# A change to a kernel

A Trainium2 kernel in raw Bass. Each change is traced through the code before it is run; then its result is given, and at the end why.

## The inputs

The reference program's inputs, by name, type and shape:

~~~text
x: float32 [3125, 256]
src: int32 [50000]
dst: int32 [50000]
L0_gnn_W1: float32 [256, 128]
L0_gnn_b1: float32 [128]
L0_gnn_W2: float32 [128, 256]
L0_gnn_b2: float32 [256]
L0_ffn_Wr: float32 [256, 8]
L0_ffn_br: float32 [8]
L0_ffn_W1: float32 [8, 256, 512]
L0_ffn_b1: float32 [8, 512]
L0_ffn_W2: float32 [8, 512, 256]
L0_ffn_b2: float32 [8, 256]
L0_ffn_gamma: float32 [256]
L0_ffn_beta: float32 [256]
L1_gnn_W: float32 [256, 256]
L1_gnn_att_src: float32 [4, 64]
L1_gnn_att_dst: float32 [4, 64]
L1_gnn_bias: float32 [256]
L1_ffn_gate_w: float32 [256, 8]
L1_ffn_gate_b: float32 [8]
L1_ffn_W1: float32 [8, 256, 512]
L1_ffn_b1: float32 [8, 512]
L1_ffn_W2: float32 [8, 512, 256]
L1_ffn_b2: float32 [8, 256]
~~~

## The kernel

This version passes the check below. Parts that the changes do not touch are left out, as marked.

~~~python
from contextlib import ExitStack
import concourse.bass as bass
from concourse import mybir
ALU = mybir.AluOpType
ACT = mybir.ActivationFunctionType
AX = mybir.AxisListType
F32 = mybir.dt.float32
BF16 = mybir.dt.bfloat16
F16 = mybir.dt.float16
I32 = mybir.dt.int32
P = 128
N, D = 3125, 256
# ... lines 13 to 15 left out
TAIL = N - (NB - 1) * P
NPAD = NB * P
GB = 5
NG = NB // GB
ET = -(-E // P)
EC = -(-ET // P)
CHK = 8
STEPS = 416
EPS = 1e-5
NE = 8
FF = 512
FC = FF // P
CH = [4] * (NB // 4) + [NB % 4]
C0 = [4 * c for c in range(len(CH))]
UN = 2 * len(CH)
DOUBLE = (8, 10, 12)
SECOND = []
for v in range(NB):
    first_left = sum(len(x) for x in SECOND)
    SECOND.append([] if v < 6 else list(range(first_left, first_left + (2 if v in DOUBLE else 1))))
LEFT = range(SECOND[-1][-1] + 1, NB)
HEADS = 4
HC = D // HEADS
ROW = D + 2 * HEADS
TU = 4
GU = -(-ET // TU)
VG = -(-(N + GU) // P)
BT = 16
BU = BT // TU
# ... lines 45 to 50 stand in the diff
CMPW = 8
assert STEPS == ET + VG - 1 and STEPS % (2 * CHK) == 0 and VG * P == CMPW * STEPS and RING % BT == 0
BIG = 1e38
SLOPE = 0.2
TJ = (2 * N + NE * (P - 1)) // P
GRP = 8
CUT = 26
XBUF = 12
XROW = D + NE
YBUF = 4
OUTR = NPAD + P
assert TJ % GRP == 0
FAR = 65536.0
CAP = float(-(-N * 5 // (4 * NE)))
assert NB == NG * GB
UE = 256
UT = -(-E // UE)
UG = 8
GRPS = -(-UT // UG)
VB = -(-(N + GRPS) // P)
PADROW = VB * P - GRPS
WIN = 16
WN = VB * P // WIN
HOT = 3
PER = 4 * HOT
WK = -(-(UT + WN) // PER) * PER
KW = NB * WIN
ABLK = NB * P
MEMW = 53200
# ... lines 80 to 82 left out
class Chain:
    def __init__(self, eng, sem):
        self.eng, self.sem, self.n, self.i, self.per = eng, sem, 0, None, 0
    def value(self):
        return self.n if self.i is None else self.i * self.per + self.n
    def mark(self, ins):
        self.n += 1
        return ins.then_inc(self.sem, 1)
    def link(self, ins):
        self.mark(ins)
        self.eng.wait_ge(self.sem, self.value())
# ... lines 94 to 99 left out
def build(nc, a, out):
    with ExitStack() as ctx:
        mem = ctx.enter_context(nc.sbuf_tensor("mem", [P, MEMW], F32))
        place = [0]
        def sb(name, shape, dt=F32, at=None):
            if at is not None:
                place[0] = at
            size = 1
            for n in shape[1:]:
                size *= n
            words = -(-size * mybir.dt.size(dt) // 4)
            ap = mem[0:shape[0], place[0]:place[0] + words]
            place[0] += words
            assert place[0] <= MEMW, (name, place[0])
            if dt != F32:
                ap = ap.bitcast(dt)[:, 0:size]
            names = ["a", "b", "c", "d"][:len(shape) - 1]
            return ap if len(names) == 1 else ap.rearrange("p (" + " ".join(names) + ") -> p " + " ".join(names), **dict(zip(names, shape[1:])))
# ... lines 118 to 128 left out
        tcol = sb("tcol", [P, EC])
        ones1 = sb("ones1", [P, 2], BF16)
        identX = sb("identX", [P, P + 1])
        ident = identX[:, 1:P + 1]
# ... lines 133 to 191 left out
        PV = sb("PV", [P, 2])
        tlo2 = sb("tlo2", [P, 2])
        thi2 = sb("thi2", [P, 2])
        tc2 = sb("tc2", [P, 2])
        tc2m = sb("tc2m", [P, 2])
        tcI = sb("tcI", [P, 2], I32)
        tcS = sb("tcS", [P, 2], I32)
        tcM = sb("tcM", [P, 2], I32)
        tcO = sb("tcO", [P, 2])
        DMC = sb("DMC", [P, 3])
        TDI = sb("TDI", [P, NB], I32)
        TDF = sb("TDF", [P, NB])
        DV = sb("DV", [P, NB])
        CNT = sb("CNT", [P, NB])
        RP = sb("RP", [P, NB + 1])
        SH1 = sb("SH1", [P, P])
        SH2 = sb("SH2", [P, P])
        ROWS = sb("ROWS", [P, NB, UE], I32)
        LT = sb("LT", [P, GB, UE])
        XL = sb("XL", [P, NB, D])
        XTL = sb("XTL", [P, 2, NPAD])
        W1 = sb("W1", [P, 2, HID])
        statsL = sb("statsL", [P, NB, 6])
        mvL = sb("mvL", [P, NB, 2])
        lowL = sb("lowL", [P, NB])
        assert place[0] <= second - NB * 3 * HID // 2 - NB * HID - NB, place[0]
        rstdL = sb("rstdL", [P, NB], at=second - NB * 3 * HID // 2 - NB * HID - NB)
        H1 = sb("H1", [P, NB, HID])
        KEYF = sb("KEYF", [P, WK, 2], at=keyAt)
# ... lines 221 to 226 stand in the diff
        DLOC = sb("DLOC", [P, STEPS])
        RG2 = sb("RG2", [P, STEPS], I32, at=row())
        LFT = sb("LFT", [P, STEPS], BF16)
        NFR = sb("NFR", [P, EC, P], BF16)
        ADE = sb("ADE", [P, STEPS, HEADS])
        SEL = sb("SEL", [P, TU, P // TU, HEADS], BF16)
        FLG = sb("FLG", [BU * HEADS, 2, TU * P + 1], BF16)
        SCF = sb("SCF", [BU * HEADS, TU * P])
        MX = sb("MX", [BU * HEADS, TU * P])
        AS = sb("AS", [P, 2, BT * HEADS])
        ZZ = sb("ZZ", [P, 2, BT * HEADS])
        biasbc = sb("biasbc", [P, D])
        ZS = sb("ZS", [P, NB, HEADS])
        DMV = sb("DMV", [P, 2, VG])
        NLV = sb("NLV", [P, VG])
        NFV = sb("NFV", [VG, P + 1])
        FL0 = sb("FL0", [VG, 2])
        ringAt = row()
        shared = sb("shared", [P, 8192], at=ringAt)
        XTF = sb("XTF", [P, NB * ROW])
        XT = XTF[:, 0:2 * NPAD].rearrange("p (k n) -> p k n", k=2)
        XN = sb("XN", [P, NB, D])
        W1E = shared[:, 0:2048].rearrange("p (a b c) -> p a b c", a=2, b=2)
        W2E = shared[:, 2048:4096].rearrange("p (a b c) -> p a b c", a=2, b=FC)
        HT = shared[:, 4096:8192].rearrange("p (a b c) -> p a b c", a=2, b=FC)
        afterRing = place[0]
        ring = sb("ring", [P, RING, ROW], at=ringAt)
        ringW = ring.rearrange("p r n -> p (r n)")
        ADR = sb("ADR", [P, EC, P, HEADS], at=ringAt + 56 * ROW)
        ADX = sb("ADX", [P, EC, HEADS, P])
        KEEP = sb("KEEP", [P, EC, P])
        ADF = sb("ADF", [P, EC, ROW])
        assert place[0] <= afterRing
        CVA = sb("CVA", [P, NB, 2, P], at=ringAt)
        LV = sb("LV", [P, HEADS, VG])
        FAC = sb("FAC", [P, HEADS, VG])
        SV = sb("SV", [VG, 2, HEADS, P])
        EN = sb("EN", [VG, 2, HEADS])
        CI = sb("CI", [VG, 2, HEADS])
        E12 = sb("E12", [P, 2, NB, HEADS])
        LF = sb("LF", [P, NB, HEADS])
        DEN = sb("DEN", [P, NB, HEADS])
        shift = sb("shift", [P, NB])
        assert place[0] <= ringAt + 8192
        SI = sb("SI", [P, EC, P], I32, at=late)
        DI = sb("DI", [P, EC, P], I32)
        SF = sb("SF", [P, EC, P])
        DF = sb("DF", [P, EC, P])
        S = sb("S", [P, EC, STEPS])
        LFR = sb("LFR", [P, EC, P], BF16)
        iotaK = sb("iotaK", [P, STEPS])
        BLK = sb("BLK", [P, STEPS])
        WIB = sb("WIB", [P, STEPS], I32)
        EPI = sb("EPI", [P, EC], I32)
        ENI = sb("ENI", [P, EC], I32)
        ELI = sb("ELI", [P, EC], I32)
        EPV = sb("EPV", [P, EC], I32)
        EPU = sb("EPU", [P, 1], I32)
# ... lines 285 to 290 stand in the diff
        CGE = sb("CGE", [P, VG * P], BF16, at=ringAt)
        CEQ = sb("CEQ", [P, VG * P], BF16)
        CEN = sb("CEN", [P, VG * P], BF16)
        assert place[0] <= ringAt + NB * ROW
        H = sb("H", [P, NB, ROW], at=afterRing)
        HN = H[:, :, 0:D]
        OH = sb("OH", [P, 2, CHK, P])
        ohAt = place[0] - 2 * CHK * P
        end = place[0]
        b1rows = sb("b1rows", [NE, FF], at=ohAt)
        b2rows = sb("b2rows", [NE, D])
        WG = sb("WG", [P, 2, ROW])
        attbc = sb("attbc", [P, 2, D])
        assert place[0] <= end
        WA = sb("WA", [P, 2, D], at=ohAt)
        stats = sb("stats", [P, NB, 6], at=end)
        mv = sb("mv", [P, NB, 2])
        rstd = sb("rstd", [P, NB])
        biasT = sb("biasT", [P, NE * FC])
        biasS = sb("biasS", [P, 2 * FC])
        msum = sb("msum", [P, 2, len(CH)])
        mean = sb("mean", [P, 2])
        Wr = sb("Wr", [P, 2, NE])
        brbc = sb("brbc", [P, NE])
        rt = sb("rt", [P, 8, NE])
        rs = sb("rs", [P, 16])
        topi = sb("topi", [P, NE], mybir.dt.uint32)
        topf = sb("topf", [P, NE])
        sel = sb("sel", [NE, 3])
# ... lines 320 to 383 left out
        ps = ctx.enter_context(nc.psum_tensor("ps", [P, 8, 512], F32))
# ... lines 385 to 411 left out
        dve_op = sem("dve_op")
# ... lines 413 to 454 left out
        plan_ready = sem("plan_ready")
        plan_ps = sem("plan_ps")
# ... lines 457 to 475 left out
        st_out = sem("st_out")
# ... lines 477 to 519 left out
        def _(sp):
# ... lines 521 to 544 left out
            for g in range(NG):
                if g < NG - 1:
                    sp.dma_start(X[:, g * GB:(g + 1) * GB, :], a["x"][g * GB * P:(g + 1) * GB * P, :].rearrange("(b p) d -> p b d", p=P)).then_inc(x_in[g], 16)
                else:
                    sp.dma_start(X[:, g * GB:NB - 1, :], a["x"][g * GB * P:(NB - 1) * P, :].rearrange("(b p) d -> p b d", p=P)).then_inc(x_in[g], 16)
                    sp.dma_start(X[0:TAIL, NB - 1, :], a["x"][(NB - 1) * P:N, :]).then_inc(x_in[g], 16)
# ... lines 551 to 580 left out
            taken = [sp.alloc_register(f"taken{k}") for k in range(2)]
            sp.load(taken, topi[0:1, 0:2])
            for k in range(2):
                e = sp.snap(taken[k], min_val=0, max_val=NE - 1)
# ... lines 585 to 601 left out
            sp.wait_ge(st_out, STEPS + 1)
            sp.dma_start(W2A[0], ff1["W2"][:, 0:P, :].rearrange("e p d -> p e d")).then_inc(experts_in, 16)
            for c in range(len(CH)):
                sp.wait_ge(x_ready, 2 * NG + c + 1)
                if c < len(CH) - 1:
                    sp.dma_start(out[C0[c] * P:(C0[c] + CH[c]) * P, :].rearrange("(b p) d -> p b d", p=P), X[:, C0[c]:C0[c] + CH[c], :]).then_inc(out_in, 16)
                else:
                    sp.dma_start(out[C0[c] * P:N, :], X[0:TAIL, C0[c], :]).then_inc(out_in, 16)
# ... lines 610 to 620 left out
        def _(pool):
# ... lines 622 to 635 left out
            pool.iota(tcol[:, :], [[P, EC]], base=0, channel_multiplier=1, allow_small_or_imprecise_dtypes=True).then_inc(consts, 1)
# ... lines 637 to 639 left out
            pool.memset(ones1[:, :], 1.0).then_inc(consts, 1)
            pool.memset(RP[:, NB:NB + 1], float(UT * UE)).then_inc(consts, 1)
# ... lines 642 to 663 left out
            for n in range(2):
                for v in range(VB):
                    if n * VB + v >= 2:
                        pool.wait_ge(picked, n * VB + v - 1)
                    if n == 1 and v == 11:
# ... lines 669 to 674 left out
                        pool.iota(iotaK[:, :], [[1, STEPS]], base=0, channel_multiplier=0, allow_small_or_imprecise_dtypes=True).then_inc(gat_consts, 1)
# ... lines 676 to 700 left out
            for t in range(ET):
                if t % QT == 0 and t + QT - 1 + LEAD - RING >= 0:
                    pool.wait_ge(st_ps, t + QT + LEAD - RING)
# ... lines 704 to 715 left out
            for c in range(len(CH)):
                bs = slice(C0[c] + (2 if c == 0 else 0), C0[c] + CH[c])
# ... lines 718 to 748 left out
        def _(act):
# ... lines 750 to 780 left out
            def cast(part, g):
                gs = slice(g * GB, (g + 1) * GB)
# ... lines 783 to 791 left out
            regs = [act.alloc_register(f"act_w{u}") for u in range(4 * EV)]
            for i in range(WK // PER):
                if i % 2 == 0:
                    n = min(2 * EV, WK // 2 - i * EV)
                    act.load(regs[0:n], RG[64:65, i * EV:i * EV + n])
                    act.load(regs[2 * EV:2 * EV + n], RG[96:97, i * EV:i * EV + n])
                for u in range(EV):
                    bank = act.snap(regs[i % 2 * EV + u], min_val=0, max_val=6 * 512)
                    to = act.snap(regs[(2 + i % 2) * EV + u], min_val=0, max_val=(VB - 1) * ABLK + P - 2 * WIN)
# ... lines 801 to 830 left out
            def deviations(c):
                bs = slice(C0[c], C0[c] + CH[c])
# ... lines 833 to 861 left out
            for c in range(EC):
                n = min(P, STEPS - c * P)
                act.activation(ADE[:, c * P:c * P + n, :], ps[:, c, :].rearrange("p (h t) -> p t h", h=HEADS)[:, 0:n, :], ACT.Copy).then_inc(ade_ready, 1)
            pool_of = regs + [act.alloc_register(f"act_s{u}") for u in range(4 * CHK - 4 * EV)]
            step_regs = [[pool_of[(2 * i + n) * CHK:(2 * i + n + 1) * CHK] for n in range(2)] for i in range(2)]
            def fetch(q, n):
                row = (34, 96)[n]
                if q < STEPS // CHK:
                    act.load(step_regs[q % 2][n], RG2[row:row + 1, q * CHK:(q + 1) * CHK])
            def take_step(k):
                q, u = divmod(k, CHK)
# ... lines 873 to 875 left out
                bank = act.snap(step_regs[q % 2][0][u], min_val=0, max_val=3 * 512)
                to = act.snap(step_regs[q % 2][1][u], min_val=0, max_val=(VG - 1) * ROW)
                act.wait_ge(st_ps, k + 1)
                if k:
                    act.wait_ge(st_out, k)
                act.activation(Uf[:, bass.ds(to, ROW)], flat[:, bass.ds(bank, ROW)], ACT.Copy).then_inc(st_out, 1)
# ... lines 882 to 885 left out
            for b in range(NBAT):
# ... lines 887 to 890 left out
                slots = slice(b * BT % RING, b * BT % RING + BT)
# ... lines 892 to 895 left out
                for s in range(2 * CHK):
                    if s == CHK + 3:
# ... lines 898 to 903 left out
            for k in range((NBAT - 1) * BT, STEPS):
                take_step(k)
            act.wait_ge(st_ps, STEPS)
            act.activation(Uf[:, (VG - 1) * ROW:VG * ROW], ps[:, (VG - 1) % 4, 0:ROW], ACT.Copy).then_inc(st_out, 1)
# ... lines 908 to 912 left out
            for b in range(2):
                for h in range(HEADS):
                    hs = slice(h * HC, (h + 1) * HC)
                    ins = act.activation(HN[:, b, hs], HN[:, b, hs], ACT.Copy, scale=E12[:, 1, b, h:h + 1])
            ins.then_inc(self_out, 1)
            for c in range(len(CH) + 1):
                if c < len(CH):
                    bs = slice(C0[c], C0[c] + CH[c])
# ... lines 921 to 926 left out
                if c < len(CH):
                    act.wait_ge(shift_ready, c + 1)
                    for b in range(C0[c], C0[c] + CH[c]):
                        ins = act.activation(XN[:, b, :], X[:, b, :], ACT.Identity, bias=shift[:, b:b + 1], scale=rstd[:, b:b + 1])
# ... lines 931 to 938 left out
            def expert_of(j):
                return act.snap(regs[j // GRP % 2][j % GRP], min_val=0, max_val=NE - 1)
            def fetch_first(j):
                if j % GRP == 0:
                    act.load(regs[j // GRP % 2], TEI[0:1, j:j + GRP])
# ... lines 944 to 956 left out
        def _(pe):
# ... lines 958 to 961 left out
            for b in range(NB):
                for c in range(2):
                    ins = pe.matmul(ps[:, 6, b:b + 1], CMPD[:, c, b * P:(b + 1) * P], ones1[:, 0:1], start=(c == 0), stop=(c == 1))
            ins.then_inc(units_ps, 1)
            pe.wait_ge(units_ready, 3)
            for v in range(VB):
                for c in range(2):
                    pe.matmul(ps[:, 5, 32 + v:33 + v], CMPV[:, c, v * P:(v + 1) * P], ones1[:, 0:1], start=(c == 0), stop=(c == 1))
# ... lines 970 to 976 left out
            def turn_inputs(c):
# ... lines 978 to 980 left out
                for k in range(2):
                    for b in range(CH[c]):
                        ins = pe.transpose(ps[:, c % 2 * 2 + k, b * P:(b + 1) * P], XL[:, C0[c] + b, k * P:(k + 1) * P], ident[:, :])
# ... lines 984 to 1008 left out
            regs = [pe.alloc_register(f"pe_w{u}") for u in range(2 * PER)]
            front = 2 * LINE
            pe.load(regs[0:front], RG[0:1, 0:front])
            pe.load(regs[PER:PER + front], RG[32:33, 0:front])
            with pe.Fori(0, WK // PER) as i:
                for m in range(2 * HOT):
# ... lines 1015 to 1017 left out
                    for u in range(2):
                        bank = pe.snap(regs[2 * m + u], min_val=0, max_val=7 * 512)
                        clear = pe.snap(regs[PER + 2 * m + u], min_val=0, max_val=7 * 512)
# ... lines 1021 to 1027 left out
                    if m == 0:
                        pe.load(regs[front:PER], RG[0:1, bass.ds(i * PER + front, PER - front)])
                    if m == 1:
                        pe.load(regs[PER + front:2 * PER], RG[32:33, bass.ds(i * PER + front, PER - front)])
                    if m == 3:
                        pe.load(regs[0:front], RG[0:1, bass.ds(i * PER + PER, front)])
                    if m == 4:
                        pe.load(regs[PER:PER + front], RG[32:33, bass.ds(i * PER + PER, front)])
            def pick(n, v):
                pe.wait_ge(agg_sb, n * VB + v + 1)
                pe.wait_ge(pick_ready, n * VB + v + 1)
                for j in (1, 2):
# ... lines 1040 to 1046 left out
                    ends = v == min(b + 1, VB - 1)
                    if n == 0:
                        ins = pe.matmul(z, CV[:, (n * VB + v) % 2, j, :], AGG[:, (n * VB + v) % 2, :], start=(v == b), stop=ends, skip_group_check=True)
                    else:
                        ins = pe.matmul(z, AGG[:, (n * VB + v) % 2, :], CV[:, (n * VB + v) % 2, j, :], start=(v == b), stop=ends, skip_group_check=True)
                    if ends and b < NB - 1:
# ... lines 1053 to 1086 left out
            pe.wait_ge(plan_ready, 1)
            for j, marks in enumerate((CGE, CEN)):
                for v in range(VG):
                    pe.matmul(ps[:, 2, 384 + 32 * j + v:385 + 32 * j + v], marks[:, v * P:(v + 1) * P], ones1[:, 0:1], start=True, stop=True)
            for v in range(VG):
                ins = pe.matmul(ps[0:VG, 2, 256:384], hotcol[:, VG - v:2 * VG - v], CEQ[:, v * P:(v + 1) * P], start=(v == 0), stop=(v == VG - 1))
            ins.then_inc(plan_ps, 1)
            for c in range(len(CH)):
                pe.wait_ge(ln_ready, len(CH) + c + 1)
                for k in range(2):
                    if c:
                        pe.wait_ge(xt_ready, 2 * len(CH) + 2 * (c - 1) + k + 1)
                    for b in range(CH[c]):
                        ins = pe.transpose(ps[:, k, b * P:(b + 1) * P], XN[:, C0[c] + b, k * P:(k + 1) * P], ident[:, :])
                    ins.then_inc(tr_ready, 1)
            for c in range(EC):
                pe.transpose(ps[:, 6, c * P:(c + 1) * P], SF[:, c, :], ident[:, :])
# ... lines 1104 to 1110 left out
            for c in range(EC):
                pe.matmul(ps[:, 3, 0:STEPS], DF[:, c, :], S[:, c, :], start=(c == 0), stop=(c == EC - 1))
            for bank, col in ((4, tcol), (5, SLC)):
                for c in range(EC):
                    ins = pe.matmul(ps[:, bank, 0:STEPS], col[:, c:c + 1].broadcast_to([P, P]), S[:, c, :], start=(c == 0), stop=(c == EC - 1))
            ins.then_inc(plan_ps, 1)
# ... lines 1117 to 1132 left out
            def second(u):
                c, k = divmod(u, 2)
                pe.wait_ge(h_ready, (u + 1) * FC)
                if u == 1:
                    pe.wait_ge(target_ready, 1)
                if u >= 2:
                    pe.wait_ge(y_taken, u - 1)
                for b in range(CH[c]):
                    o = (4 + 2 * (u % 2)) * 512 + b * D
                    for f in range(FC):
                        ins = pe.matmul(flat[:, o:o + D], HT[:, u % 2, f, b * P:(b + 1) * P], W2E[:, k, f, :], start=(f == 0), stop=(f == FC - 1))
                ins.then_inc(y_ps, 1)
            def turn(c):
                pe.wait_ge(ln2_ready, c + 1)
                if c:
                    pe.wait_ge(h3_ready, C0[c])
                for k in range(2):
                    for b in range(CH[c]):
                        ins = pe.transpose(ps[:, 2 + k, b * P:(b + 1) * P], XN[:, C0[c] + b, k * P:(k + 1) * P], ident[:, :])
                ins.then_inc(tr2_ready, 1)
            def project_rows(c):
                pe.wait_ge(xt2_ready, 2 * c + 2)
                pe.wait_ge(wg_ready, 1)
                for b in range(CH[c]):
                    if b >= 2:
                        pe.wait_ge(h3_ready, C0[c] + b - 1)
                    for k in range(2):
                        ins = pe.matmul(ps[:, 2 + b % 2, 0:ROW], XT[:, k, (C0[c] + b) * P:(C0[c] + b + 1) * P], WG[:, k, :], start=(k == 0), stop=(k == 1))
                    ins.then_inc(h3_ps, 1)
            pe.wait_ge(xt_ready, 4 * len(CH))
# ... lines 1163 to 1168 stand in the diff
                    second(u - 1)
            second(UN - 1)
            for c in range(len(CH) - 2, len(CH)):
                turn(c)
                project_rows(c)
            def flag_rows(b):
                pe.wait_ge(flag_ready, b)
                u = b * BT % P // TU
                for j in range(TU):
                    ins = pe.matmul(ps[0:BU * HEADS, 5, j * P:(j + 1) * P], SEL[:, j, u:u + BU, :].rearrange("p u h -> p (u h)"), NFR[:, b * BT // P, :], start=True, stop=True)
                ins.then_inc(flag_ps, 1)
            def logit_rows(b):
                pe.wait_ge(as_ready, b + 1)
                if b:
                    pe.wait_ge(mx_ready, b)
                for j in range(TU):
                    ins = pe.transpose(ps[0:BU * HEADS, 4, j * P:(j + 1) * P], AS[:, b % 2, j * BU * HEADS:(j + 1) * BU * HEADS], ident[:, :])
                ins.then_inc(as_ps, 1)
            def maxima(b):
                pe.wait_ge(mx_ready, b + 1)
                if b:
                    pe.wait_ge(gap_ready, b)
                w = BU * HEADS
                for j in range(TU):
                    ins = pe.transpose(ps[:, 6, j * w:(j + 1) * w], MX[:, j * P:(j + 1) * P], ident[0:w, 0:w])
                ins.then_inc(mx_ps, 1)
# ... lines 1195 to 1204 stand in the diff
                        fetch(0, n)
                pe.wait_ge(hot_ready, q + 1)
                for s in range(CHK):
                    k = q * CHK + s
                    slot = pe.snap(step_regs[q % 2][0][s], min_val=0, max_val=(RING - 1) * ROW)
                    bank = pe.snap(step_regs[q % 2][1][s], min_val=0, max_val=3 * 512)
                    clear = pe.snap(step_regs[q % 2][2][s], min_val=0, max_val=3 * 512)
                    if s % QT == 0:
                        pe.wait_ge(msg_ready, min(k // QT + 1, QUADS))
# ... lines 1214 to 1221 stand in the diff
            pe.wait_ge(fill_ready, 1)
            for c in range(EC):
                for h in range(HEADS):
                    ins = pe.transpose(ps[:, c, h * P:(h + 1) * P], ADX[:, c, h, :], ident[:, :])
            ins.then_inc(ade_ps, 1)
            pe.wait_ge(ade_ready, EC)
            for bank in (0, 3):
                pe.matmul(ps[:, bank, 0:ROW], zeroG[:, 0:P], zeroG[:, :], start=True, stop=False, skip_group_check=True)
            pe.wait_ge(rg_ready, 1)
            for b in range(NBAT):
                if b + 1 < NBAT:
                    flag_rows(b + 1)
                logit_rows(b)
                if b:
                    steps(2 * b - 2)
                maxima(b)
                if b:
                    steps(2 * b - 1)
            for q in range(2 * NBAT - 2, STEPS // CHK):
                steps(q)
            pe.wait_ge(lv_ready, 1)
            for h in range(HEADS):
                ins = pe.transpose(ps[0:VG, 4, h * P:(h + 1) * P], LV[:, h, :], ident[:, :])
            ins.then_inc(lv_ps, 1)
            pe.wait_ge(ends_ready, 1)
            pe.matmul(ps[0:VG, 5, 0:HEADS], identX[0:VG, 0:VG], EN[:, 0, :], start=True, stop=True)
            pe.matmul(ps[0:VG, 5, HEADS:2 * HEADS], identX[0:VG, 2:VG + 2], EN[:, 1, :], start=True, stop=True).then_inc(ends_ps, 1)
            pe.wait_ge(lx_ready, 1)
            for h in range(HEADS):
                ins = pe.transpose(ps[:, 6, h * VG:(h + 1) * VG], SV[:, 1, h, :], ident[0:VG, 0:VG])
# ... lines 1252 to 1268 left out
            def turn_rows(c):
# ... lines 1270 to 1272 left out
                for k in range(2):
                    for b in range(CH[c]):
                        ins = pe.transpose(ps[:, 4 + k, b * P:(b + 1) * P], XN[:, C0[c] + b, k * P:(k + 1) * P], ident[:, :])
# ... lines 1276 to 1293 left out
            pe.transpose(ps[:, 7, 0:NE * FC], b1r32[:, :], ident[0:NE * FC, 0:NE * FC]).then_inc(b1t_ps, 1)
# ... lines 1295 to 1306 left out
            def tile_transpose(j):
# ... lines 1308 to 1310 left out
                for k in range(2):
                    ins = pe.transpose(ps[:, j % 2, k * P:(k + 1) * P], XST[:, j % XBUF, k * P:(k + 1) * P], ident[:, :])
# ... lines 1313 to 1324 left out
            def tile_second(j):
                if j % GRP == 0:
                    pe.load(regs, TEI[0:1, j:j + GRP])
                e = pe.snap(regs[j % GRP], min_val=0, max_val=NE - 1)
# ... lines 1329 to 1343 left out
        def _(dve):
            ch = Chain(dve, dve_op)
# ... lines 1346 to 1364 left out
            dve.wait_ge(dve_op, ch.value())
            dve.nop().then_inc(units_ready, 1)
            for c in range(2):
                ch.mark(dve.tensor_scalar(CMPV[:, c, :], iotaV[:, :], PV[:, c:c + 1], None, ALU.is_ge))
# ... lines 1369 to 1373 left out
            ch.link(dve.tensor_scalar(TDF[:, :], ps[:, 6, 0:NB], float(UT - 1), None, ALU.min))
# ... lines 1375 to 1379 left out
            for c in range(2):
                ch.mark(dve.tensor_scalar(S2[:, c, :], iotaV[:, 0:WK], tlo2[:, c:c + 1], None, ALU.is_ge))
            dve.wait_ge(dve_op, ch.value())
            for c in range(2):
                ch.mark(dve.scalar_tensor_tensor(S2[:, c, :], iotaV[:, 0:WK], thi2[:, c:c + 1], S2[:, c, :], ALU.is_le, ALU.mult))
            dve.wait_ge(dve_op, ch.value())
            dve.nop().then_inc(units_ready, 1)
# ... lines 1387 to 1393 left out
            dve.wait_ge(dve_op, ch.value())
            for b in range(NB):
                ch.mark(dve.bn_aggr(mvL[:, b, :], statsL[:, b, :]))
            dve.wait_ge(dve_op, ch.value())
# ... lines 1398 to 1404 left out
            ch.link(dve.scalar_tensor_tensor(KEYF[:, :, :], WKF[:, :].unsqueeze(2).broadcast_to([P, WK, 2]), -float(WIN),
                                             ps[:, 2:4, 0:WK].rearrange("p j k -> p k j"), ALU.mult, ALU.add))
            dve.nop().then_inc(units_ready, 1)
            ch.mark(dve.tensor_copy(SLO[:, :, :, :], SLI[:, :, :].unsqueeze(3).broadcast_to([P, WK, 2, 2])))
            ch.mark(dve.tensor_scalar(TMPK[:, :, :], KEYF[:, :, :], 0.0, 8192.0, ALU.is_lt, ALU.mult))
            ch.link(dve.tensor_scalar(FARK[:, :, :], KEYF[:, :, :], float(WIN), 8192.0, ALU.is_ge, ALU.mult))
# ... lines 1411 to 1416 left out
            for row, add in ((0, 0.0), (32, 1.0)):
                r = slice(row, row + 1)
# ... lines 1419 to 1421 left out
            r, m = slice(64, 65), slice(0, WK // 2)
# ... lines 1423 to 1426 left out
            r = slice(96, 97)
# ... lines 1428 to 1432 left out
            ch.link(dve.scalar_tensor_tensor(RG[r, m], RG[r, m], float(ABLK), WI[r, m], ALU.mult, ALU.add))
            dve.nop().then_inc(units_ready, 1)
            for g in range(NG):
                gs = slice(g * GB, (g + 1) * GB)
                dve.wait_ge(row_in[g], 16 * GB)
                ch.link(dve.tensor_tensor(LT[:, :, :], ROWS[:, gs, :], DV[:, gs].unsqueeze(2).broadcast_to([P, GB, UE]), ALU.is_lt))
                ch.link(dve.tensor_reduce(CNT[:, gs], LT[:, :, :], AX.X, ALU.add))
            ch.link(dve.scalar_tensor_tensor(RP[:, 0:NB], TDF[:, :], float(UE), CNT[:, :], ALU.mult, ALU.add))
            dve.nop().then_inc(deg_ready, 1)
# ... lines 1442 to 1445 left out
            ch.link(dve.scalar_tensor_tensor(CNT[:, :], DV[:, :], float(DUMP), RP[:, 0:NB], ALU.add, ALU.subtract))
            ch.link(dve.scalar_tensor_tensor(CNT[:, :], dinv[:, :], 0.9, CNT[:, :], ALU.is_ge, ALU.mult))
# ... lines 1448 to 1459 left out
            for g in range(NG):
                gs = slice(g * GB, (g + 1) * GB)
                dve.tensor_tensor(H1[:, gs, :], H1[:, gs, :], rstdL[:, gs].unsqueeze(2).broadcast_to([P, GB, HID]), ALU.mult).then_inc(scaled, 1)
            for part in range(2):
                for g in range(NG):
                    gs = slice(g * GB, (g + 1) * GB)
                    dve.wait_ge(parts, part * NG + g + 1)
                    dve.tensor_tensor(H1[:, gs, :], H1[:, gs, :], HS[0][:, gs, part, :], ALU.subtract).then_inc(scaled, 1)
            dve.nop().then_inc(deg_ready, 1)
# ... lines 1469 to 1481 left out
            def gather_parts(n, v):
# ... lines 1483 to 1485 left out
                dve.tensor_reduce(AGG[:, (n * VB + v) % 2, :], ps[:, (n * VB + v) % 2, 0:3 * HID].rearrange("p (t n) -> p n t", t=3), AX.X, ALU.add).then_inc(agg_sb, 1)
# ... lines 1487 to 1502 left out
            ch.link(dve.tensor_copy(SLC[:, :], tcol[:, :]))
            for j in range(1, EC * P // RING + 1):
                ch.link(dve.tensor_scalar(SLT[:, :], tcol[:, :], float(RING * j), float(RING), ALU.is_ge, ALU.mult))
                ch.link(dve.tensor_tensor(SLC[:, :], SLC[:, :], SLT[:, :], ALU.subtract))
            ch.mark(dve.tensor_scalar(SLC[:, :], SLC[:, :], float(ROW), None, ALU.mult))
            ch.link(dve.tensor_scalar(SLT[:, 0:1], iotaP[:, :], 34.0, None, ALU.is_equal))
            ch.mark(dve.scalar_tensor_tensor(endc[:, 2:3], iotaP[:, :], -32.0, SLT[:, 0:1], ALU.add, ALU.add))
            ch.mark(dve.tensor_scalar(endc[:, 3:4], iotaP[:, :], float(TAIL), None, ALU.is_lt))
            ch.mark(dve.tensor_scalar(endc[:, 1:2], iotaP[:, :], float(VG - 1), -BIG, ALU.is_ge, ALU.mult))
            ch.link(dve.tensor_copy(TID[:, 0, 0:1], iotaP[:, :]))
            ch.link(dve.tensor_scalar(TID[:, 0, 0:1], TID[:, 0, 0:1], TU - 1, None, ALU.bitwise_and))
            ch.mark(dve.tensor_scalar(endc[:, 0:1], TID[:, 0, 0:1], float(TU - 1), None, ALU.is_equal))
# ... lines 1515 to 1520 left out
            def finish2(b):
                if b % GB == 0:
                    g = b // GB
                    dve.wait_ge(x_in[g], 64 if g == NG - 1 else 32)
                    xg = X[:, g * GB:(g + 1) * GB, :]
                    ch.link(dve.tensor_tensor(xg, xg, b2bc[:, :].unsqueeze(1).broadcast_to([P, GB, D]), ALU.add))
                dve.wait_ge(o_ps, b + 1)
                dve.scalar_tensor_tensor(X[:, b, :], ps[:, 2 + b % 2, 0:D], dinv[:, b:b + 1], X[:, b, :], ALU.mult, ALU.add).then_inc(o_taken, 1)
            def stats_of(b):
                dve.wait_ge(o_taken, b + 1)
                ch.mark(dve.bn_stats(stats1[:, b, :], X[:, b, :]))
# ... lines 1532 to 1534 left out
            def plan_steps():
# ... lines 1536 to 1544 left out
                ch.mark(dve.tensor_tensor(thi[:, :], ELI[:, :], tcol[:, :], ALU.add))
                ch.link(dve.tensor_tensor(tlo[:, :], EPV[:, :], tcol[:, :], ALU.add))
                for c in range(EC):
                    ch.mark(dve.tensor_scalar(S[:, c, :], iotaK[:, :], tlo[:, c:c + 1], None, ALU.is_ge))
                dve.wait_ge(dve_op, ch.value())
                for c in range(EC):
                    ch.mark(dve.scalar_tensor_tensor(S[:, c, :], iotaK[:, :], thi[:, c:c + 1], S[:, c, :], ALU.is_le, ALU.mult))
            def plan_flags():
# ... lines 1553 to 1557 left out
                ch.mark(dve.tensor_scalar(NFR[:, :, 0], NFR[:, :, 0], -BIG, None, ALU.mult))
                ch.link(dve.tensor_scalar(NFR[:, :, 1:P], LFR[:, :, 0:P - 1], -BIG, None, ALU.mult))
            def plan_rows():
                ch.link(dve.tensor_tensor(PV1[:, :], EPU[:, :], iotaP[:, :], ALU.add))
                ch.link(dve.tensor_scalar(PVI[:, :], iotaC[:, 0:CMPW], -float(STEPS), PV1[:, 0:1], ALU.mult, ALU.add))
                ch.link(dve.tensor_scalar(PVN[:, :], PVI[:, :], -1.0, None, ALU.add))
                for marks, at, op in ((CGE, PVI, ALU.is_ge), (CEQ, PVI, ALU.is_equal), (CEN, PVN, ALU.is_equal)):
                    for i in range(CMPW):
                        ch.mark(dve.tensor_scalar(marks[:, i * STEPS:(i + 1) * STEPS], iotaK[:, :], at[:, i:i + 1], None, op))
                dve.wait_ge(dve_op, ch.value())
                dve.nop().then_inc(plan_ready, 1)
            for v in range(VB):
# ... lines 1570 to 1578 left out
                if v >= 8:
                    dve.wait_ge(dve_op, ch.value())
# ... lines 1581 to 1592 left out
            dve.wait_ge(dve_op, ch.value())
            spread_of(SECOND[VB - 2] + rest)
            dve.wait_ge(dve_op, ch.value())
            dve.nop().then_inc(var_ready, 1)
            dve.nop().then_inc(x_ready, NG)
# ... lines 1598 to 1600 left out
            for c in range(len(CH)):
                for b in range(C0[c], C0[c] + CH[c]):
                    ins = dve.tensor_scalar(XN[:, b, :], X[:, b, :], mv1[:, b, 0:1], rstd[:, b:b + 1], ALU.subtract, ALU.mult)
# ... lines 1604 to 1606 left out
            def plan_marks():
                dve.wait_ge(plan_ps, 1)
# ... lines 1609 to 1611 left out
                ch.mark(dve.tensor_scalar(NFV[:, 0:P], ps[0:VG, 2, 256:384], BIG, -BIG, ALU.mult, ALU.add))
                ch.mark(dve.memset(NFV[:, P:P + 1], 0.0))
                dve.wait_ge(dve_op, ch.value())
                ch.link(dve.tensor_copy(FL0[:, 0:1], NFV[:, 0:1]))
                ch.mark(dve.memset(NFV[:, 0:1], 0.0))
            plan_marks()
            dve.wait_ge(xt_ready, 4 * len(CH))
            ch.link(dve.tensor_reduce(mean[:, :], msum[:, :, :], AX.X, ALU.add))
            dve.tensor_scalar(mean[:, :], mean[:, :], 1.0 / N, None, ALU.mult).then_inc(mean_ready, 1)
            dve.wait_ge(logits_ps, 1)
            def softmax(n, w):
                ch.link(dve.tensor_reduce(rs[:, 12:13], rt[:, 2 * n, 0:w], AX.X, ALU.max))
                dve.tensor_scalar(rs[:, n:n + 1], rs[:, 12:13], -1.0, None, ALU.mult).then_inc(exp_in, 1)
                dve.wait_ge(exp_out, n + 1)
                ch.link(dve.reciprocal(rs[:, 8 + n:9 + n], rs[:, 4 + n:5 + n]))
                ch.link(dve.tensor_scalar(rt[:, 2 * n + 1, 0:w], rt[:, 2 * n + 1, 0:w], rs[:, 8 + n:9 + n], None, ALU.mult))
            ch.link(dve.tensor_tensor(rt[:, 0, :], ps[:, 0, 0:NE], brbc[:, :], ALU.add))
            softmax(0, NE)
            ch.link(dve.tensor_scalar(rt[:, 6, :], rt[:, 1, :], float(N), None, ALU.mult))
            ch.link(dve.reciprocal(rt[:, 7, :], rt[:, 6, :]))
            ch.link(dve.tensor_scalar(rt[:, 7, :], rt[:, 7, :], CAP, 1.0, ALU.mult, ALU.min))
            ch.link(dve.tensor_tensor(rt[:, 2, :], rt[:, 1, :], rt[:, 7, :], ALU.mult))
            softmax(1, NE)
            ch.link(dve.max(rt[:, 4, :], rt[:, 3, :]))
            ch.link(dve.max_index(topi[:, :], rt[:, 4, :], rt[:, 3, :]))
            dve.nop().then_inc(route_done, 1)
            ch.link(dve.tensor_copy(topf[:, :], topi[:, :]))
            softmax(2, 2)
            ch.link(dve.tensor_scalar(sel[:, 0:2], topf[0:NE, 0:2], iotaP[0:NE, 0:1], None, ALU.is_equal))
            ch.link(dve.tensor_tensor(rs[0:NE, 13:15], sel[:, 0:2], rt[0:NE, 5, 0:2], ALU.mult))
            dve.tensor_tensor(sel[:, 2:3], rs[0:NE, 13:14], rs[0:NE, 14:15], ALU.add).then_inc(sel_out, 1)
            dve.wait_ge(plan_ps, 2)
            ch.mark(dve.tensor_copy(IDX[:, :], ps[:, 6, 0:STEPS]))
            ch.mark(dve.tensor_copy(LFT[:, :], ps[:, 7, 0:STEPS]))
# ... lines 1646 to 1651 stand in the diff
                ch.mark(dve.tensor_tensor(HN[:, g * GB:(g + 1) * GB, :], XN[:, g * GB:(g + 1) * GB, :],
                                          ps[:, 2, D:2 * D].unsqueeze(1).broadcast_to([P, GB, D]), ALU.add))
            dve.wait_ge(dve_op, ch.value())
            dve.nop().then_inc(target_ready, 1)
            for g in range(NG):
                xg = X[:, g * GB:(g + 1) * GB, :]
                ch.mark(dve.tensor_tensor(xg, xg, betbc[:, :].unsqueeze(1).broadcast_to([P, GB, D]), ALU.add))
            dve.wait_ge(dve_op, ch.value())
            r, w = slice(32, 35), slice(96, 97)
            ch.mark(dve.tensor_scalar(WIB[r, :], BLK[r, :], endc[r, 2:3], None, ALU.add))
# ... lines 1662 to 1667 stand in the diff
            for n in range(2):
                ch.link(dve.tensor_tensor(WA[:, :, :], WG[:, :, 0:D], attbc[:, n:n + 1, :].broadcast_to([P, 2, D]), ALU.mult))
                ch.link(dve.tensor_reduce(WG[:, :, D + n * HEADS:D + (n + 1) * HEADS], WA[:, :, :].rearrange("p k (h c) -> p k h c", c=HC), AX.X, ALU.add))
            dve.nop().then_inc(wg_ready, 1)
            def scales(source, blocks, n):
                for b in blocks:
                    ch.mark(dve.bn_stats(stats[:, b, :], source[:, b, :]))
                dve.wait_ge(dve_op, ch.value())
                for b in blocks:
                    ins = dve.bn_aggr(mv[:, b, :], stats[:, b, :])
                    if b < blocks[-1]:
                        ch.mark(ins)
                ins.then_inc(var2_ready, 1)
                bs = slice(blocks[0], blocks[-1] + 1)
                dve.wait_ge(std2_ready, n)
                ch.link(dve.reciprocal(rstd[:, bs], rstd[:, bs]))
            for c in range(len(CH)):
                blocks = range(C0[c], C0[c] + CH[c])
                for k in range(2):
                    dve.wait_ge(y_ps, 2 * c + k + 1)
                    for b in blocks:
                        o = (4 + 2 * k) * 512 + (b - C0[c]) * D
                        ins = dve.scalar_tensor_tensor(HN[:, b, :], flat[:, o:o + D], rt[:, 5, k:k + 1], HN[:, b, :], ALU.mult, ALU.add)
                        if b < blocks[-1]:
                            ch.mark(ins)
                    ins.then_inc(y_taken, 1)
                    dve.wait_ge(y_taken, 2 * c + k + 1)
                scales(HN, blocks, 2 * c + 1)
                for b in blocks:
                    ch.mark(dve.tensor_scalar(HN[:, b, :], HN[:, b, :], mv[:, b, 0:1], rstd[:, b:b + 1], ALU.subtract, ALU.mult))
                dve.wait_ge(dve_op, ch.value())
                bs = slice(C0[c], C0[c] + CH[c])
                ch.link(dve.tensor_tensor(HN[:, bs, :], HN[:, bs, :], gambc[:, :].unsqueeze(1).broadcast_to([P, CH[c], D]), ALU.mult))
                ch.link(dve.tensor_tensor(X[:, bs, :], X[:, bs, :], HN[:, bs, :], ALU.add))
                scales(X, blocks, 2 * c + 2)
                for b in blocks:
                    ins = dve.tensor_scalar(XN[:, b, :], X[:, b, :], mv[:, b, 0:1], rstd[:, b:b + 1], ALU.subtract, ALU.mult)
# ... lines 1705 to 1708 left out
            dve.nop().then_inc(x_ready, NG)
# ... lines 1710 to 1713 left out
            ch.link(dve.tensor_scalar(KEEP[:, :, :], NFR[:, :, :], -1.0, None, ALU.is_ge))
# ... lines 1715 to 1720 left out
            dve.wait_ge(dve_op, ch.value())
            dve.nop().then_inc(fill_ready, 1)
# ... lines 1723 to 1725 left out
            def hots(q):
                if q >= 2:
                    dve.wait_ge(st_ps, (q - 1) * CHK)
                dve.tensor_tensor(OH[:, q % 2, :, :], iotaQ.unsqueeze(1).broadcast_to([P, CHK, P]),
                                  DLOC[:, q * CHK:(q + 1) * CHK].unsqueeze(2).broadcast_to([P, CHK, P]), ALU.is_equal).then_inc(hot_ready, 1)
            def maxima(b):
# ... lines 1732 to 1735 left out
                ch.mark(dve.tensor_tensor_scan(SCF[:, :], FLG[:, b % 2, 0:w], rows[:, 0:w], -BIG, ALU.add, ALU.max))
                ch.link(dve.tensor_tensor_scan(MX[:, ::-1], FLG[:, b % 2, w:0:-1], rows[:, ::-1], -BIG, ALU.add, ALU.max))
# ... lines 1738 to 1752 left out
            def messages(b):
                dve.wait_ge(exp_ready, 2 * b + 2)
                for t in range(b * BT, min(b * BT + BT, QUADS * QT), QT):
                    rows = ring[:, t % RING:t % RING + QT, :]
                    m = rows[:, :, 0:D].rearrange("p k (n c) -> p k n c", c=HC)
                    dve.tensor_tensor(m, m, PR[:, t - b * BT:t - b * BT + QT, :].unsqueeze(3).broadcast_to([P, QT, HEADS, HC]), ALU.mult).then_inc(msg_ready, 1)
# ... lines 1759 to 1765 left out
            for q in range(2 * NBAT - 1, STEPS // CHK):
                hots(q)
            dve.wait_ge(st_out, STEPS + 1)
            top = LV.rearrange("p h v -> p v h")
            ch.link(dve.tensor_scalar(top, U[:, :, D:D + HEADS], 0.5, -BIG, ALU.is_lt, ALU.mult))
            dve.tensor_tensor(top, top, U[:, :, D + HEADS:ROW], ALU.add).then_inc(lv_ready, 1)
            dve.wait_ge(lv_ps, 1)
            def row_maxima(initial):
# ... lines 1774 to 1778 left out
                dve.wait_ge(dve_op, ch.value())
            row_maxima(lambda d, h: -BIG)
# ... lines 1781 to 1794 left out
            dve.wait_ge(dve_op, ch.value())
            dve.nop().then_inc(small_ready, 1)
            def scale_rows(m):
                vs = slice(4 * m, min(4 * m + 4, VG))
# ... lines 1799 to 1801 left out
            def shares():
# ... lines 1803 to 1808 left out
                dve.wait_ge(dve_op, ch.value())
                dve.nop().then_inc(self_in, 1)
# ... lines 1811 to 1817 left out
            def shifts(c):
                bs = slice(C0[c], C0[c] + CH[c])
# ... lines 1820 to 1822 left out
            def join(c):
                n, bs = CH[c], slice(C0[c], C0[c] + CH[c])
# ... lines 1825 to 1841 left out
                dve.scalar_tensor_tensor(X[:, bs, :], hg, 0.0, X[:, bs, :], ALU.max, ALU.add).then_inc(x_ready, 1)
                dve.wait_ge(x_ready, 2 * NG + c + 1)
                blocks = range(C0[c], C0[c] + n)
                for b in blocks:
                    ch.mark(dve.bn_stats(stats[:, b, :], X[:, b, :]))
                dve.wait_ge(dve_op, ch.value())
# ... lines 1848 to 1860 left out
            ch.mark(dve.tensor_scalar(valid, iotaP[:, :], float(TAIL), None, ALU.is_lt))
            ch.mark(dve.tensor_scalar(rowP[:, :], iotaP[:, :], 1.0, None, ALU.add))
            ch.mark(dve.tensor_scalar(dumpP[:, :], iotaP[:, :], float(NPAD + 1), None, ALU.add))
            ch.mark(dve.tensor_scalar(early, iotaC[:, 0:NE], -1.0, float(NE), ALU.mult, ALU.add))
# ... lines 1865 to 1867 left out
            ch.link(dve.tensor_reduce(rstd[:, :], CW[:, :, :], AX.X, ALU.max))
            dve.tensor_tensor(CW[:, :, :], CW[:, :, :], rstd[:, :].unsqueeze(2).broadcast_to([P, NB, NE]), ALU.subtract).then_inc(exp_in, 1)
            dve.wait_ge(exp_out, 4)
            ch.link(dve.tensor_reduce(rstd[:, :], CW[:, :, :], AX.X, ALU.add))
            ch.link(dve.reciprocal(rstd[:, :], rstd[:, :]))
            ch.link(dve.tensor_tensor(CW[:, :, :], CW[:, :, :], rstd[:, :].unsqueeze(2).broadcast_to([P, NB, NE]), ALU.mult))
            def best(of, chosen):
                ch.link(dve.tensor_reduce(rstd[:, :], of, AX.X, ALU.max))
                ch.link(dve.tensor_tensor(chosen, of, rstd[:, :].unsqueeze(2).broadcast_to([P, NB, NE]), ALU.is_equal))
                ch.link(dve.tensor_tensor(chosen, chosen, early.unsqueeze(1).broadcast_to([P, NB, NE]), ALU.mult))
                ch.link(dve.tensor_reduce(rstd[:, :], chosen, AX.X, ALU.max))
# ... lines 1879 to 1890 left out
            ch.link(dve.tensor_scalar(sizesI, INCL.rearrange("p (e b) -> p e b", **by_e)[:, :, NB - 1], float(P - 1), None, ALU.add))
# ... lines 1892 to 1895 left out
            ch.link(dve.tensor_scalar(sizes, sizes, float(P), None, ALU.mult))
# ... lines 1897 to 1899 left out
            for s, far in ((1, None), (0, FAR)):
# ... lines 1901 to 1904 left out
                ch.link(dve.tensor_reduce(POS[:, :, s], SLOTM, AX.X, ALU.min if far else ALU.max))
# ... lines 1906 to 1912 left out
            for m0 in range(0, PAIR, CUT):
                ms = slice(m0, min(m0 + CUT, PAIR))
# ... lines 1915 to 1921 left out
                dve.wait_ge(dve_op, ch.value())
                dve.nop().then_inc(inv_ready, 1)
            ch.link(dve.tensor_tensor(TCMP, upto.unsqueeze(1).broadcast_to([P, TJ, NE]), iotaC[:, 0:TJ].unsqueeze(2).broadcast_to([P, TJ, NE]), ALU.is_le))
            ch.link(dve.tensor_reduce(TEF, TCMP, AX.X, ALU.add))
            ch.mark(dve.tensor_scalar(TEI, TEF, float(NE - 1), None, ALU.min))
            dve.wait_ge(dve_op, ch.value())
            dve.nop().then_inc(routed, 1)
            dve.wait_ge(inv_ps, 1)
            ch.link(dve.tensor_copy(TEF, ps[:, 6, 0:TJ]))
            ch.link(dve.scalar_tensor_tensor(TOKEN, ps[:, 6, TJ:2 * TJ], float(P), TEF, ALU.mult, ALU.add))
# ... lines 1932 to 1935 left out
            regs = [[dve.alloc_register(f"dve_e{i}_{u}") for u in range(GRP)] for i in range(2)]
            def tile_enter(j):
                if j % GRP == 0:
                    dve.load(regs[j // GRP % 2], TEI[0:1, j:j + GRP])
# ... lines 1940 to 1942 left out
            def tile_leave(j):
                e = dve.snap(regs[j // GRP % 2][j % GRP], min_val=0, max_val=NE - 1)
# ... lines 1945 to 1975 left out
~~~

## The check

Each version is built for the chip and then run in the instruction-level simulator with its race detector on. The run must end, and the outputs must be finite and agree with the reference within bounds. A version can fail by a data race, a semaphore race, a deadlock, NaN or inf, wrong values, a read of memory that it has not written, or a refusal by the build. The simulator fills memory that was never written with NaN and refuses most reads of bytes that still belong to an earlier tile.

## Change 1, to the kernel above

~~~diff
--- before.py
+++ after.py
@@ -45,6 +45,7 @@
 NBAT = -(-ET // BT)
 RING = 80
 QT = 4
+PAIRED = 2
 QUADS = -(-ET // QT)
 LEAD = VG - 1
 DUMP = ET * P
@@ -221,6 +222,7 @@
         assert place[0] <= keyAt + 4 * UE
         X = sb("X", [P, NB, D], at=base)
         late = place[0]
+        NQ = STEPS // PAIRED
         U = sb("U", [P, VG, ROW])
         Uf = U.rearrange("p v n -> p (v n)")
         IDX = sb("IDX", [P, STEPS], I32)
@@ -285,6 +287,8 @@
         PV1 = sb("PV1", [P, 1])
         PVI = sb("PVI", [P, CMPW])
         PVN = sb("PVN", [P, CMPW])
+        GCOL = sb("GCOL", [P, EC])
+        GFAR = sb("GFAR", [P, EC])
         tlo = sb("tlo", [P, EC])
         thi = sb("thi", [P, EC])
         assert place[0] <= late + VG * ROW
@@ -1163,6 +1167,11 @@
             pe.wait_ge(bias_ready, 1)
             for u in range(UN):
                 first(u)
+                if u == 2:
+                    pe.wait_ge(plan_ready, 2)
+                    for c in range(EC):
+                        ins = pe.matmul(ps[:, 3, 0:NQ], ones1[:, 0:1].broadcast_to([P, P]), S[:, c, P:P + NQ // 2].bitcast(BF16), start=(c == 0), stop=(c == EC - 1))
+                    ins.then_inc(plan_ps, 1)
                 if u >= 4:
                     (project_rows if u % 2 else turn)(u // 2 - 2)
                 if u:
@@ -1195,10 +1204,14 @@
             more = [pe.alloc_register(f"pe_s{u}") for u in range(6 * CHK - 2 * PER)]
             pool_of = regs + more
             step_regs = [[pool_of[(3 * i + n) * CHK:(3 * i + n + 1) * CHK] for n in range(3)] for i in range(2)]
+            pair_regs = [[pe.alloc_register(f"pe_p{i}_{u}") for u in range(CHK // PAIRED)] for i in range(2)]
+            least = pe.alloc_register("pe_least")
             def fetch(q, n):
                 row = (0, 32, 33)[n]
                 if q < STEPS // CHK:
                     pe.load(step_regs[q % 2][n], RG2[row:row + 1, q * CHK:(q + 1) * CHK])
+                    if n == 2:
+                        pe.load(pair_regs[q % 2], RG2[64:65, q * CHK // PAIRED:(q + 1) * CHK // PAIRED])
             def steps(q):
                 if q == 0:
                     for n in range(3):
@@ -1214,8 +1227,9 @@
                     pe.matmul(flat[:, bass.ds(bank, ROW)], OH[:, q % 2, s, :], ringW[:, bass.ds(slot, ROW)], start=False, stop=False, skip_group_check=True).then_inc(st_ps, 1)
                     if s in (1, 3, 5):
                         fetch(q + 1, s // 2)
-                    if k >= 2:
-                        pe.wait_ge(st_out, k - 1)
+                    if s % PAIRED == 0:
+                        pe.reg_alu(least, pair_regs[q % 2][s // PAIRED], 1, ALU.max)
+                        pe.wait_ge(st_out, pe.snap(least, min_val=1, max_val=STEPS))
                     pe.matmul(flat[:, bass.ds(clear, ROW)], zeroG[:, 0:P], zeroG[:, :], start=True, stop=False, skip_group_check=True)
             pe.wait_ge(h3_ready, NB)
             flag_rows(0)
@@ -1646,6 +1660,18 @@
             ch.mark(dve.tensor_copy(RG2[0:1, :], ps[0:1, 5, 0:STEPS]))
             ch.link(dve.tensor_tensor(BLK[:, :], iotaK[:, :], ps[:, 4, 0:STEPS], ALU.subtract))
             ch.link(dve.scalar_tensor_tensor(DLOC[:, :], BLK[:, :], -float(P), ps[:, 3, 0:STEPS], ALU.mult, ALU.add))
+            whole = STEPS // P
+            ch.mark(dve.tensor_scalar(GFAR[:, :], tcol[:, :], float(STEPS), BIG, ALU.is_ge, ALU.mult))
+            ch.mark(dve.tensor_tensor(S[:, 0:whole, 0:P], BLK[:, 0:whole * P].rearrange("p (c j) -> p c j", j=P), ident.unsqueeze(1).broadcast_to([P, whole, P]), ALU.mult))
+            ch.link(dve.tensor_tensor(S[:, whole, 0:STEPS - whole * P], BLK[:, whole * P:STEPS], ident[:, 0:STEPS - whole * P], ALU.mult))
+            ch.mark(dve.tensor_reduce(GCOL[:, 0:whole], S[:, 0:whole, 0:P], AX.X, ALU.add))
+            ch.link(dve.tensor_reduce(GCOL[:, whole:EC], S[:, whole:EC, 0:STEPS - whole * P], AX.X, ALU.add))
+            ch.link(dve.tensor_tensor(GCOL[:, :], GCOL[:, :], GFAR[:, :], ALU.add))
+            ends = BLK[:, :].rearrange("p (q s) -> p q s", s=PAIRED)[:, :, PAIRED - 1]
+            for c in range(EC):
+                ch.mark(dve.tensor_scalar(S[:, c, P:P + NQ // 2].bitcast(BF16), ends, -2.0, GCOL[:, c:c + 1], ALU.add, ALU.is_ge))
+            dve.wait_ge(dve_op, ch.value())
+            dve.nop().then_inc(plan_ready, 1)
             dve.wait_ge(bias_ps, 1)
             dve.tensor_copy(biasT[:, 0:2 * FC].rearrange("p (k f) -> p k f", k=2), ps[:, 2, 0:2 * FC].rearrange("p (f k) -> p k f", k=2)).then_inc(bias_ready, 1)
             for g in range(NG):
@@ -1662,6 +1688,9 @@
             ch.link(dve.tensor_scalar(BLK[w, :], BLK[w, :], -1.0, 0.0, ALU.add, ALU.max))
             ch.mark(dve.tensor_scalar(RG2[r, :], WIB[r, :], 3, 9, ALU.bitwise_and, ALU.logical_shift_left))
             ch.mark(dve.tensor_scalar(RG2[w, :], BLK[w, :], float(ROW), None, ALU.mult))
+            t, quads = slice(64, 65), slice(0, NQ)
+            dve.wait_ge(plan_ps, 3)
+            ch.mark(dve.tensor_scalar(RG2[t, quads], ps[t, 3, quads], 1.0, None, ALU.max))
             dve.wait_ge(dve_op, ch.value())
             dve.nop().then_inc(rg_ready, 1)
             dve.wait_ge(att_in, 64)
~~~

### Trace

**Step 1. The hunks in order.**
1. `PAIRED = 2`, a constant.
2. `NQ = STEPS // PAIRED` = 208.
3. `GCOL`, `GFAR`: two [128, 4] fp32 buffers in the region that starts at `late`.
4. PE at `u == 2`: waits `plan_ready` 2, four matmuls into bank 3 columns 0:208, increment of `plan_ps`.
5. PE registers: 8 `pair_regs` and one `least`. `fetch` with n = 2 also loads RG2 row 64.
6. `steps`: the wait on `st_out` moves to even s, with its value in a register.
7. DVE: builds `GCOL` and a bf16 indicator inside `S`, then `plan_ready`.
8. DVE: RG2 row 64 is written from bank 3 after `plan_ps` 3.

**Step 2. Constants and space.** `VG * P == CMPW * STEPS` gives VG = 3328/128 = 26, so ET = 391, EC = 4, ROW = 264. The `late` region in words: SI, DI, SF, DF 2048; S 1664; LFR 256; iotaK, BLK, WIB 1248; EPI to EPU 17; PV1, PVI, PVN 17; GCOL, GFAR 8; tlo, thi 8. That makes 5266 against 26·264 = 6864, and the assert holds.

**Step 3. What does the DVE block compute?** `whole` = 3, and the remainder is 416 − 384 = 32. `S[p, c, j] = BLK[p, 128c+j] * ident[p, j]`, reduced over j, leaves `GCOL[p, c] = BLK[128c+p]`, the window of step 128c+p, since BLK is the same in every partition. For c = 3 and p ≥ 32 the sum is 0, and GFAR adds 1e38 exactly there (`tcol >= 416`). The indicator is `ends - 2 >= GCOL`, where `ends[q] = BLK[2q+1]`. The BIG entries never count. Summed, the value for pair q is the number of steps whose window is at most BLK[2q+1] − 2.

Is every read ordered? The `link` on DLOC closes BLK. The `link` on `S[:, whole, ...]` waits for the chain's whole count, so GFAR and both S products are complete. The second reduce and the GCOL addition are links too. The final `dve.wait_ge(dve_op, ch.value())` precedes `plan_ready`. Each same-engine read after write thus has the semaphore wait that the Trainium skill's Vector engine page demands.

**Step 4. Can S be overwritten there?** The old readers are the PE matmuls that produced banks 3 to 5. `dve.wait_ge(plan_ps, 2)` stands before IDX is copied, and the second `plan_ps` increment sits on the last matmul of that group. Matmuls complete in program order, so those readers are done. The indicator occupies words 128:232, while the products use 0:128; they do not overlap. 104 words bitcast to 208 bf16 elements, the width of `ends`.

**Step 5. Operands of the new matmul.** `ones1` is bf16 and so is the bitcast S; 0 and 1 are exact, and PSUM adds in fp32. Output [128, 208] fits one bank, start at c = 0 and stop at c = 3. All 208 columns of each c were written. The stationary column is broadcast with step 0, as `tcol` already is in fp32; the tensor engine page's fast-load range of −1,023 to 1,024 includes 0.

**Step 6. Does anything else hold bank 3 meanwhile?** DLOC's read of bank 3 is completed before `plan_ready` 2. The next printed writer of bank 3 is `turn(0)` at u = 4, behind `ln2_ready` 1. DVE reaches chunk 0's normalised rows only after the RG2 read and its `dve_op` wait. The body of `first` is left out; `turn` writes banks 2 and 3 between calls of `first` with no wait on `h_ready`, which fits `first` staying off those banks.

**Step 7. Can the new waits form a cycle?** PE waits `bias_ready` before the loop, and DVE posts it after the `plan_ready` nop, so `plan_ready` 2 is already met at u = 2. DVE then waits `plan_ps` 3. Before it, PE runs first(0), first(1), second(0), first(2). `second(0)` needs only `h_ready` 4; `target_ready` and `y_taken` belong to later calls, and `target_ready` is posted before DVE stops here anyway. The printed waits contain no cycle.

**Step 8. Row 64.** Printed RG2 rows are 0, 32 to 34 and 96, so 64 is free. One PSUM input at partition 64, int32 output to SBUF at partition 64: legal. `rg_ready` follows a complete chain wait. The load takes columns 4q to 4q+4 into four registers; q = 51 takes 204:208. The load for q+1 at s = 5 goes to the other half of `pair_regs`, so registers in use survive.

**Step 9. Is the weaker wait sufficient?** `endc[:, 2]` is 0, 1, 3 at partitions 32, 33, 34. At window v, PE adds into bank v mod 4, clears bank v+1, and ACT copies bank v−1. Clearing v+1 destroys v−3, which ACT steps of window v−2 read. The required value is the count of steps with window ≤ v−2, exactly the number computed.

Pair (k, k+1): the wait uses v = BLK[k+1], the larger window, so both clears are covered. Pending ACT steps then have window ≥ v−1 and read banks v−2 or v−1, while PE touches v and v+1. The first matmul of the next pair runs before its own wait and may enter v+1, already covered. These four are distinct modulo 4, so no PSUM collision arises either.

**Step 10. Trips.** At k = 0 the count is 0 and `max` makes it 1: PE waits for ACT step 0, which needs `st_ps` 1, already posted by matmul 0. In general, windows grow by at most one per step, so the value at even k is at most k. The former code required k at step k+1. At k = 12 it may need ACT step 11, behind ACT's work at s = CHK + 3; that work relates to `maxima(1)`, issued before `steps(1)`. At k = 414 the value is at most 414. No new cycle follows.

**Step 11. Who relied on PE's clear staying at most two steps ahead of ACT?** Hot matrices are reused on `st_ps`, ring slots on `st_ps`, and ACT itself waits `st_ps` k+1 and `st_out` k. U overlays S, but ACT writes U only after matmul step 0, long after PE's reads of S. Nothing printed depended on the removed lag.

**Step 12. Builder matters.** `least` is rewritten each pair and snapped each time, so the value is fresh. The PE's named step registers total 48 + 9 = 57. Later PE registers are left out, and the Trainium skill does not give a limit; that stays a small risk.

**Step 13. Forecast.** No fault was followed to a failure. The riskiest access is the clear of bank v+1 while ACT lags; `ALU.add, ALU.is_ge` with −2.0 on `ends` closes it. The remaining doubt is the register budget and the register-valued wait. A pass is expected.

Verdict before the run: it passes the check (chance of passing: 77 in 100).

### Result

The version passed the check. It also gave the right result on a Trainium2 chip.

## Why change 1 passed

A near version failed with a data race:

~~~text
PsumBankConflict: PSUM bank conflict (core 0): PE WRITE(ps) and the earlier Activation READ(ps) both use PSUM bank 2, partitions 0-31, and nothing orders them: the earlier instruction is Activation instruction #918 and engine PE is only synchronized with Activation instructions through #901.
Prior Instruction I-13317 : ACT Activation out=[dt.float32@mem_set:R[Activation_tmp_13315][[53200, 128], [1, 264]]] in=[dt.float32@ps_set:R[Activation_tmp_13309][[4096, 128], [1, 264]], 0, 1, 0] func=ActivationFunctionType.Copy  update:S[st_out]++1
[cut]
~~~

From that version to this one (the hunks that bear on the fault; 4 others are left out):

~~~diff
--- before.py
+++ after.py
@@ -1227,6 +1228,6 @@
                     if s in (1, 3, 5):
                         fetch(q + 1, s // 2)
-                    if s % QT == 0:
-                        pe.reg_alu(least, quad_regs[q % 2][s // QT], 1, ALU.max)
+                    if s % PAIRED == 0:
+                        pe.reg_alu(least, pair_regs[q % 2][s // PAIRED], 1, ALU.max)
                         pe.wait_ge(st_out, pe.snap(least, min_val=1, max_val=STEPS))
                     pe.matmul(flat[:, bass.ds(clear, ROW)], zeroG[:, 0:P], zeroG[:, :], start=True, stop=False, skip_group_check=True)
@@ -1667,7 +1668,7 @@
             ch.link(dve.tensor_reduce(GCOL[:, whole:EC], S[:, whole:EC, 0:STEPS - whole * P], AX.X, ALU.add))
             ch.link(dve.tensor_tensor(GCOL[:, :], GCOL[:, :], GFAR[:, :], ALU.add))
-            ends = BLK[:, :].rearrange("p (q s) -> p q s", s=QT)[:, :, QT - 1]
+            ends = BLK[:, :].rearrange("p (q s) -> p q s", s=PAIRED)[:, :, PAIRED - 1]
             for c in range(EC):
-                ch.mark(dve.tensor_scalar(S[:, c, P:P + NQ // 2].bitcast(BF16), ends, -3.0, GCOL[:, c:c + 1], ALU.add, ALU.is_ge))
+                ch.mark(dve.tensor_scalar(S[:, c, P:P + NQ // 2].bitcast(BF16), ends, -2.0, GCOL[:, c:c + 1], ALU.add, ALU.is_ge))
             dve.wait_ge(dve_op, ch.value())
             dve.nop().then_inc(plan_ready, 1)
~~~

Four PSUM banks rotate. At a step of window v, rows 32, 33 and 34 of `RG2` hold banks v, v+1 and v+3 modulo 4: PE adds into v and clears v+1, and ACT copies v-1. So the clear of v+1 overwrites the bank of v-3, which ACT reads in the steps of window v-2. Before it, every ACT step of window at most v-2 must have finished.

`ends, -2.0, GCOL[:, c:c + 1], ALU.add, ALU.is_ge` counts exactly those steps, with v the last window of the pair, and `pe.wait_ge(st_out, ...)` waits for them once per pair.

The near version waited once in four steps and used `-3.0`. ACT steps of window v-2 could then still be reading bank v-3 while PE cleared v+1, the same bank. The message fits: PE writes bank 2, ACT instruction #918 reads it, and PE is synchronized only through #901. It does not say which PE write; the clear is likely.

In a pair the last window is at most one above the first, so the `-2.0` count never includes a step that PE has yet to issue. With four steps the last can be three higher, and a `-2.0` count could ask for such a step (not run). The rule of one engine per bank and quadrant is on the PSUM page; the distance of two comes from the code.

The trace in hindsight. The forecast was right. Step 9 decided it: it derived that clearing v+1 hits the bank that ACT reads in window v-2, and matched this to the printed threshold; the near version's `-3.0` leaves out exactly that window. Step 10's bound, at most k at even k, rules out a wait on an unissued step.

Step 6 on `first`, and step 10 on ACT's work at `s == CHK + 3`, rested on left-out lines. The pass settles the doubts of step 13, the PE register budget and the register-valued wait, for the build and the simulator; the separate chip run gave the right result.

To carry over. When a per-step wait on a rotating PSUM bank becomes one wait per group, derive from the bank offsets which reader steps the group's last clear overwrites, and check both that the waited count covers them and that it never asks for a step not yet issued.
